# Two graph layers with residual layer norms, using two-level Winograd products

A Trainium2 kernel in Tile, and a series of changes to it. Each change is traced through the code, then its result is given.

The kernel walks 64 graphs in 32 pairs; pass j runs layer 0 of pair j and layer 1 of pair j - 1, and a tail finishes the last pair. The layers' products are split by one or two levels of Winograd sums into 128-row matmuls that accumulate in four pairs of PSUM banks, and the `py` and `pu` pairs swap roles after each pass but the first. Vector, scalar and GpSimd work is either issued directly or queued in ranked chains, which `tick` issues when a modelled engine time `free` comes within `room` of a modelled `clock`, and which `flush` issues at once. `InOrder` and `mm` keep each engine's instructions in program order, and Tile adds the waits between engines and hands out slots at first writes. Except for the last pair, scores are turned and broadcast through DRAM for the softmax over 256 nodes, and results leave on the sync queue.

## The reference

~~~python
import numpy as np
import jax
import jax.numpy as jnp
def _softmax(x, axis=-1):
    return jax.nn.softmax(x, axis=axis)
def _gelu(x):
    return jax.nn.gelu(x, approximate=True)
def _silu(x):
    return jax.nn.silu(x)
def _sigmoid(x):
    return jax.nn.sigmoid(x)
def _layernorm(x, axis=-1, eps=1e-5):
    m = jnp.mean(x, axis=axis, keepdims=True)
    v = jnp.var(x, axis=axis, keepdims=True)
    return (x - m) / jnp.sqrt(v + eps)
def _scatter_add(tgt, idx, src, axis=0):
    return tgt.at[idx].add(src)
def _segment_sum(src, seg, n):
    return jax.ops.segment_sum(src, seg, n)
kernel_name = 'mk_adj_resnorm_d2_adj_512_bfedf4'
def setup_inputs(seed: int = 0):
    np.random.seed(seed)
    _w = jnp.asarray
    def _rec_inputs():
        import jax
        import jax.numpy as jnp
        _gk = jax.random.key(seed)
        x = -0.0003929 + 0.9999 * jax.random.normal(jax.random.fold_in(_gk, 1), (64, 256, 512), jnp.float32)
        _a = jax.random.bernoulli(jax.random.fold_in(_gk, 2), 0.125, (64, 256, 256))
        _a = jnp.logical_or(_a, jnp.swapaxes(_a, -1, -2))
        _a = jnp.logical_or(_a, jnp.eye(256, dtype=bool))
        _af = _a.astype(jnp.float32)
        _af = _af * jax.random.uniform(jax.random.fold_in(_gk, 3), (64, 256, 256), jnp.float32, 0.05, 1)
        adj = _af
        _nm = jnp.ones((64, 256), dtype=bool)
        nodemask = jnp.where(_nm, 1.0, 0.0).astype(jnp.float32)
        return x, adj, nodemask
    x, adj, nodemask = _rec_inputs()
    def _L0_gnn_setup():
        import jax, jax.numpy as jnp
        import numpy as np
        EPS = 1e-06
        key = jax.random.key(seed)
        k1, k2, k3 = jax.random.split(key, 3)
        B, N, F, O = (8, 4096, 512, 512)
        x = jax.random.normal(k1, (B, N, F), dtype=jnp.float32)
        adj = jax.random.uniform(k2, (B, N, N), dtype=jnp.float32)
        W = jax.random.normal(k3, (O, 2 * F), dtype=jnp.float32) * (1.0 / np.sqrt(2 * F))
        return {'x': x, 'adj': adj, 'W': W}
    _L0_gnn_all = _L0_gnn_setup()
    _L0_gnn_in = {k: v for k, v in _L0_gnn_all.items() if k in ('W', )}
    del _L0_gnn_all
    def _L1_gnn_setup():
        import jax, jax.numpy as jnp
        import numpy as np
        B, N, IN_DIM, ATT_DIM = (2, 8192, 512, 512)
        key = jax.random.key(seed)
        k1, k2, k3, k4 = jax.random.split(key, 4)
        X = jax.random.normal(k1, (B, N, IN_DIM), dtype=jnp.float32)
        adj = jax.random.uniform(k2, (B, N, N), dtype=jnp.float32)
        mask = jnp.ones((B, N), dtype=jnp.float32)
        Wqk = jax.random.normal(k3, (IN_DIM, 2 * ATT_DIM), dtype=jnp.float32) / np.sqrt(IN_DIM)
        Wv = jax.random.normal(k4, (IN_DIM, IN_DIM), dtype=jnp.float32) / np.sqrt(IN_DIM)
        return {'X': X, 'adj': adj, 'mask': mask, 'Wqk': Wqk, 'Wv': Wv}
    _L1_gnn_all = _L1_gnn_setup()
    _L1_gnn_in = {k: v for k, v in _L1_gnn_all.items() if k in ('Wqk', 'Wv', )}
    del _L1_gnn_all
    return {
        "x": x,
        "adj": adj,
        "nodemask": nodemask,
        "L0_gnn_W": _L0_gnn_in["W"],
        "L1_gnn_Wqk": _L1_gnn_in["Wqk"],
        "L1_gnn_Wv": _L1_gnn_in["Wv"],
    }
def reference(x, adj, nodemask, L0_gnn_W, L1_gnn_Wqk, L1_gnn_Wv):
    import jax
    import jax.numpy as jnp
    def _L0_gnn_ref(x, adj, W):
        import jax, jax.numpy as jnp
        import numpy as np
        EPS = 1e-06
        deg = jnp.sum(adj, axis=-1, keepdims=True)
        agg = jnp.einsum('bij,bjf->bif', adj, x) / jnp.maximum(deg, EPS)
        cat = jnp.concatenate([x, agg], axis=2)
        out = jnp.einsum('bnf,of->bno', cat, W)
        return jax.nn.relu(out)
    def _L1_gnn_ref(X, adj, mask, Wqk, Wv):
        import jax, jax.numpy as jnp
        import numpy as np
        B, N, IN_DIM, ATT_DIM = (2, 8192, 512, 512)
        qk = X @ Wqk
        q, k = jnp.split(qk, 2, axis=-1)
        v = X @ Wv
        att_dim = q.shape[-1]
        inv_scale = 1.0 / jnp.sqrt(jnp.float32(att_dim))
        k_m = k * mask[:, :, None]
        agg = jnp.einsum('bij,bjd->bid', adj, k_m)
        w = inv_scale * mask * jnp.einsum('bid,bid->bi', q, agg)
        L = jax.nn.softmax(w, axis=1)[:, :, None] * v
        return L
    x = _layernorm(x + _L0_gnn_ref(x, adj, L0_gnn_W), axis=-1)
    x = _layernorm(x + _L1_gnn_ref(x, adj, nodemask, L1_gnn_Wqk, L1_gnn_Wv), axis=-1)
    return x
~~~

## The kernel

This version passes the check below.

~~~python
from collections import deque
from contextlib import ExitStack
import concourse.bass as bass
import concourse.tile as tile
from concourse import mybir
from concourse._compat import with_exitstack
from concourse.masks import make_identity
F32 = mybir.dt.float32
BF16 = mybir.dt.bfloat16
AF = mybir.ActivationFunctionType
OP = mybir.AluOpType
AX = mybir.AxisListType
P = 128
Q = 32
DEG_EPS = 1e-6
LN_EPS = 1e-5
A11, A21, A12, A22 = ((u, v) for u in range(2) for v in range(2))
S1, S2, S3, S4 = range(4)
class Side:
    def __init__(self, pool, name):
        self.pool, self.name = pool, name
        self.a = pool.tile([P, 2, 2, 2, 2, P], F32, name=name)
        self.s = self.i = None
    def open_sums(self):
        self.s = self.pool.tile([P, 2, 4, 2, P], F32, name=self.name + "_s")
        self.i = self.pool.tile([P, 4, 3, P], F32, name=self.name + "_i")
    def block(self, s, ks):
        return self.s[:, ks, s] if isinstance(s, int) else self.a[:, ks, s[0], :, s[1]]
    def chunk(self, s, k, e):
        return self.s[:, k, s, e] if isinstance(s, int) else self.a[:, k, s[0], e, s[1]]
    def first_row(self, k, e):
        return self.a[:, k, :, e, 0]
class InOrder:
    def __init__(self, tc, engine, clock, cost):
        self.tc, self.engine, self.clock, self.cost, self.free = tc, engine, clock, cost, 0.0
    def __getattr__(self, name):
        def do(out, *args, **kwargs):
            size = 1
            for n in out.shape[1:]:
                size *= n
            self.free = max(self.free, self.clock[0]) + self.cost(name, size)
            return self.tc.keep_in_program_order(getattr(self.engine, name)(out, *args, **kwargs))
        return do
@with_exitstack
def resnorm_kernel(
    ctx: ExitStack,
    tc: tile.TileContext,
    x: bass.AP,
    x_t: bass.AP,
    adj: bass.AP,
    adj_t: bass.AP,
    mask_t: bass.AP,
    w_t: bass.AP,
    wqk_t: bass.AP,
    wv: bass.AP,
    out: bass.AP,
):
    nc = tc.nc
    B, N, F = x.shape
    A = wqk_t.shape[0] // 2
    NT, NF, NA = N // P, F // P, A // P
    H, HF = NF // 2, F // 2
    NP = B // 2
    assert NT == 2 and NF == 4 and B % 2 == 0
    inv_scale = 1.0 / float(A) ** 0.5
    nc.scalar.preload_act_table_set("natural_log_exp_and_others")
    const = ctx.enter_context(tc.tile_pool(name="const", bufs=1))
    pool = ctx.enter_context(tc.tile_pool(name="pool", bufs=1))
    small = ctx.enter_context(tc.tile_pool(name="small", bufs=4))
    psum = ctx.enter_context(tc.tile_pool(name="psum", bufs=1, space=bass.MemoryType.PSUM))
    dram = ctx.enter_context(tc.tile_pool(name="dram", bufs=2, space=bass.MemoryType.DRAM))
    banks = [[psum.tile([P, F], F32, name=f"bank{2 * n + k}") for k in range(2)] for n in range(4)]
    (adjs, rows, xs, Xs, rdegs, sumsA, sumsM, owns, ys, zs, aggs, vs, x1Ts, scores, columns, rows_d, rows_w,
     probs) = ({} for _ in range(18))
    clock, chains = [0.0], []
    vec = InOrder(tc, nc.vector, clock, lambda name, n: 0.07 + n / 960)
    act = InOrder(tc, nc.scalar, clock,
                  lambda name, n: 0.07 + n / 1200 if name == "copy" else 0.2 + n / 1000)
    gp = InOrder(tc, nc.gpsimd, clock, lambda name, n: 0.0)
    room = {vec: 0.6, act: 0.6}
    def queue(rank, name, *steps):
        chains.append((rank, name, [clock[0]], deque(steps)))
        chains.sort(key=lambda c: c[0])
    def step(chain):
        _, _, ready, steps = chain
        eng, work = steps.popleft()
        work()
        ready[0] = eng.free + 0.3 if steps and steps[0][0] is not eng else 0.0
        if not steps:
            chains.remove(chain)
    def tick():
        while True:
            for c in list(chains):
                if c[2][0] <= clock[0] and c[3][0][0].free <= clock[0] + room[c[3][0][0]]:
                    step(c)
                    break
            else:
                return
    def flush(*names):
        while True:
            c = next((c for c in chains if not names or c[1] in names), None)
            if not c:
                return
            step(c)
    def run(order, **units):
        for name in order.split():
            units[name].pop(0)()
    places = [None]
    def mm(ps, a, b, start=False):
        tc.keep_in_program_order(nc.tensor.matmul(ps, a, b, start=start, stop=True, skip_group_check=True))
        clock[0] += 0.86 if ps.shape[-1] == F else 0.43
    def first(out, in_):
        return tc.keep_in_program_order(nc.sync.dma_start(out, in_))
    send = first
    def load_adj(j):
        adjs[j] = pool.tile([P, 2, NT, N], F32, name="adj", bufs=2)
        for k in range(2):
            first(adjs[j][:, k], adj_t[2 * j + k].rearrange("(t p) i -> p t i", p=P))
    def load_rows(j):
        rows[j] = pool.tile([P, 2 * NT * F], F32, name="turn")[:, :2 * NT * N].rearrange(
            "p (k t n) -> p k t n", k=2, t=NT)
        for k in range(2):
            first(rows[j][:, k], adj[2 * j + k].rearrange("(t p) j -> p t j", p=P))
    def load_x(j):
        xs[j] = pool.tile([P, 2, NT, F], F32, name="x")
        for k in range(2):
            first(xs[j][:, k], x[2 * j + k].rearrange("(t p) f -> p t f", p=P))
    def load_xT(j):
        Xs[j] = Side(pool, "xT")
        for k in range(2):
            first(Xs[j].a[:, k].rearrange("p h e t n -> p (h e) (t n)"),
                   x_t[2 * j + k].rearrange("(c p) n -> p c n", p=P))
    w0 = const.tile([P, 2 * NF, F], F32, name="w0")
    w1 = const.tile([P, 2 * NF, F], F32, name="w1")
    setup = ExitStack()
    sp = setup.enter_context(tc.tile_pool(name="setup", bufs=1))
    wqk = sp.tile([P, 2 * NA, F], F32, name="wqk")
    for a in range(NA):
        src = wqk_t.rearrange("(h a p) f -> a p h f", p=P, h=2)[a]
        first(wqk.rearrange("p (h a) f -> a p h f", h=2)[a], src)
    w0_of = w_t.rearrange("(k h p) o -> k p h o", p=P, h=H)
    for k in (0, 2):
        first(w0[:, k * H:(k + 1) * H, :], w0_of[k])
    load_xT(0)
    for k in (3, 1):
        first(w0[:, k * H:(k + 1) * H, :], w0_of[k])
    load_adj(0)
    load_rows(0)
    load_x(0)
    mask_sb = const.tile([P, B, NT], F32, name="mask_sb")
    first(mask_sb, mask_t)
    first(w1[:, NF:, :], wv.rearrange("(c p) o -> p c o", p=P))
    ident = const.tile([P, P], F32, name="ident")
    make_identity(nc, ident)
    eps = const.tile([P, 1], F32, name="eps")
    vec.memset(eps, LN_EPS)
    wide = [const.tile([P, Q], F32, name=f"wide{k}") for k in (0, 1)]
    for w in wide:
        vec.memset(w, 0.0)
    ones = const.tile([1, P], BF16, name="ones")
    vec.memset(ones, 1.0)
    def fill(pair):
        for k in range(2):
            mm(pair[k].rearrange("p (a n) -> p a n", n=P), ones,
               ones[:, None, :].to_broadcast([1, F // P, P]), start=True)
    for pair in banks:
        fill(pair)
    def weight_product(c, ps):
        def unit(a):
            def go():
                mm(ps, wqk[:, a, c * P:(c + 1) * P], wqk[:, NA + a, :], start=(a == 0))
                if a == NA - 1:
                    act.copy(w1[:, c, :], ps)
                tick()
            return go
        return [unit(a) for a in range(NA)]
    def weight_sums(w, name, do):
        b11, b21, b12, b22 = (w[:, k * H:(k + 1) * H, :] for k in range(4))
        t1, t2, t4 = (const.tile([P, H, F], F32, name=f"{name}{k}") for k in (1, 2, 4))
        it = const.tile([P, 3, 3, HF], F32, name=f"{name}i")
        sides = {"B22": b22, "T2": t2, "T3": b12, "T4": t4}
        sub = lambda *args: do(lambda: vec.tensor_sub(*args))
        sub(t1, b12, b11)
        sub(t2, b22, t1)
        sub(b12, b22, b12)
        sub(t4, b21, t2)
        both = w[:, :NF, :].rearrange("p (h e) f -> p h e f", h=2)
        for b, k in ((both, slice(0, 2)), (t1[:, None], slice(2, 3))):
            c11, c12, c21, c22 = (b[:, :, e, h * HF:(h + 1) * HF] for e in range(2) for h in range(2))
            i1, i2, i4 = (it[:, r, k] for r in range(3))
            sub(i1, c12, c11)
            sub(i2, c22, i1)
            sub(c12, c22, c12)
            sub(i4, c21, i2)
        for n, (p, b) in enumerate((("P1", b11), ("P2", b21), ("P5", t1))):
            sides[p] = {"B11": b[:, 0, :HF], "B21": b[:, 1, :HF], "B22": b[:, 1, HF:], "T3": b[:, 0, HF:],
                        "T1": it[:, 0, n], "T2": it[:, 1, n], "T4": it[:, 2, n]}
        return sides
    def outer_sums(X, eng, ks=slice(0, 2)):
        if X.s is None:
            X.open_sums()
        a = lambda s: X.block(s, ks)
        return [(eng, lambda: eng.tensor_add(a(S1), a(A21), a(A22))),
                (eng, lambda: eng.tensor_sub(a(S2), a(S1), a(A11))),
                (eng, lambda: eng.tensor_sub(a(S3), a(A11), a(A21))),
                (eng, lambda: eng.tensor_sub(a(S4), a(A12), a(S2)))]
    def run_now(steps):
        for _, work in steps:
            work()
    def inner_sums(X, eng, part):
        if X.s is None:
            X.open_sums()
        ks, b = ((slice(0, 2), X.first_row), (slice(2, 3), lambda k, e: X.s[:, k, S1:S1 + 1, e]))[part]
        a11, a12, a21, a22 = (b(k, e) for k in range(2) for e in range(2))
        i = [X.i[:, r, ks] for r in range(4)]
        for to, op, c, d in ((i[0], OP.add, a21, a22), (i[1], OP.subtract, i[0], a11),
                             (i[2], OP.subtract, a11, a21), (i[3], OP.subtract, a12, i[1])):
            eng.tensor_tensor(to, c, d, op=op)
    def adj_sums(j):
        a, s = adjs[j], pool.tile([P, 4, 2, P], F32, name="sa", bufs=2)
        a11, a21, a12, a22 = (a[:, :, t, h * P:(h + 1) * P] for t in range(2) for h in range(2))
        gp.tensor_add(s[:, 0], a21, a22)
        gp.tensor_sub(s[:, 1], s[:, 0], a11)
        gp.tensor_sub(s[:, 2], a11, a21)
        gp.tensor_sub(s[:, 3], a12, s[:, 1])
        return {"A11": a11, "A12": a12, "A22": a22, "S1": s[:, 0], "S2": s[:, 1], "S3": s[:, 2], "S4": s[:, 3]}
    def mask_adj(j):
        def mask(k, t):
            act.activation(adjs[j][:, k, t], adjs[j][:, k, t], AF.Copy,
                           scale=mask_sb[:, 2 * j + k, t:t + 1])
        queue(4, "mask", *[(act, lambda k=k, t=t: mask(k, t)) for k in range(2) for t in range(NT)])
    def degrees(j):
        deg = small.tile([P, 2, NT], F32, name="deg")
        rdeg = rdegs[j] = small.tile([P, 2, NT], F32, name="rdeg")
        r = rows.pop(j)
        def degree(k, t):
            act.activation(r[:, k, t], r[:, k, t], AF.Copy, accum_out=deg[:, k, t:t + 1])
        def invert():
            vec.tensor_scalar(rdeg, deg, DEG_EPS, None, op0=OP.max)
            vec.reciprocal(rdeg, rdeg)
        queue(2, "degrees", *[(act, lambda k=k, t=t: degree(k, t)) for k in range(2) for t in range(NT)],
              (vec, invert))
    def inner(p, X, sides, w, q, done=lambda fifth: None):
        n, block = {"P1": (0, A11), "P2": (1, A12), "P5": (2, S1)}[p]
        b = sides[p]
        s = lambda r: X.i[:, r, n]
        lo, hi = w[:, :HF], w[:, HF:]
        fifth = []
        def first_two():
            mm(hi, s(0), b["T1"], start=True)
            mm(lo, X.chunk(block, 0, 0), b["B11"])
            act.copy(q[0][:, :HF], lo)
            tick()
        def second():
            mm(lo, s(1), b["T2"])
            act.copy(q[0][:, HF:], lo)
            tick()
        def third():
            mm(lo, s(2), b["T3"])
            act.copy(q[1].rearrange("p (h f) -> p h f", h=2),
                           lo[:, None, :].to_broadcast([P, 2, HF]))
            fifth.append(small.tile([P, HF], F32, name="fifth", bufs=3))
            act.copy(fifth[0], hi)
            mm(q[0][:, :HF], X.chunk(block, 0, 1), b["B21"])
            tick()
        def last_two():
            mm(q[1][:, :HF], X.chunk(block, 1, 1), b["T4"])
            mm(q[0][:, HF:], s(3), b["B22"])
            if p != "P2":
                for k in range(2):
                    vec.tensor_add(q[k][:, HF:], q[k][:, HF:], fifth[0])
            done(fifth[0])
            tick()
        return [first_two, second, third, last_two]
    def add_fifth(to, fifth):
        return vec.tensor_add(to, to, fifth[:, None, :].to_broadcast([P, 2, HF]))
    def outer(ps, k, X, slot, b, done=None):
        def unit(e):
            def go():
                mm(ps[k], X.chunk(slot, k, e), b[:, e])
                if e == H - 1 and done:
                    done(k)
                tick()
            return go
        return [unit(e) for e in range(H)]
    def sums_T(val):
        b11, b12, b21, b22 = (val[:, :, t, h * HF:(h + 1) * HF] for t in range(NT) for h in range(2))
        tv = pool.tile([P, 4, 2, HF], F32, name="tv")
        t1, t2, t3, t4 = (tv[:, r] for r in range(4))
        vec.tensor_sub(t1, b12, b11)
        vec.tensor_sub(t2, b22, t1)
        vec.tensor_sub(t3, b22, b12)
        vec.tensor_sub(t4, b21, t2)
        return {"B11": b11, "B21": b21, "B22": b22, "T1": t1, "T2": t2, "T3": t3, "T4": t4}
    def gather(a, w, dst, u, p5, p2):
        r11, r12, r21, r22 = (dst[:, :, t, h * HF:(h + 1) * HF] for t in range(NT) for h in range(2))
        def twice(ps, s, b, start=True):
            for k in range(2):
                mm(ps[:, k * HF:(k + 1) * HF], a[s][:, k], w[b][:, k], start=start and k == 0)
        def of(ps):
            return ps.rearrange("p (k f) -> p k f", k=2)
        def u1():
            twice(u, "A11", "B11")
            act.copy(r11, of(u))
            tick()
        def g2():
            twice(p2, "A12", "B21")
            vec.tensor_add(r11, of(p2), r11)
            tick()
        def g5():
            twice(p5, "S1", "T1")
            tick()
        def u2():
            twice(u, "S2", "T2", start=False)
            act.copy(r12, of(u))
            tick()
        def u3():
            twice(u, "S3", "T3", start=False)
            act.copy(r22, of(u))
            vec.tensor_add(r22, of(p5), r22)
            tick()
        def g3():
            twice(p5, "S4", "B22", start=False)
            vec.tensor_add(r12, of(p5), r12)
            tick()
        def u4():
            twice(u, "A22", "T4", start=False)
            act.copy(r21, of(u))
            tick()
        return dict(a=[u1], b=[g2], c=[g5], d=[u2], e=[u3], f=[g3], g=[u4])
    def layer_norm(src, mv, n):
        rstd, shift = (small.tile([P, n], F32, name=x) for x in ("rstd", "shift"))
        def stats(t):
            st = small.tile([P, 6], F32, name="st")
            vec.bn_stats(st, src[:, t])
            vec.bn_aggr(mv[:, t], st)
        def factor():
            act.activation(rstd, mv[:, :, 1], AF.Ln, bias=eps)
            act.activation(rstd, rstd, AF.Exp, scale=-0.5)
        def shifts():
            vec.scalar_tensor_tensor(shift, mv[:, :, 0], -1.0, rstd, op0=OP.mult, op1=OP.mult)
        def scale(t):
            act.activation(src[:, t], src[:, t], AF.Identity, bias=shift[:, t:t + 1], scale=rstd[:, t:t + 1])
        return [(vec, lambda t=t: stats(t)) for t in range(n)], [(act, factor), (vec, shifts)] + [
            (act, lambda t=t: scale(t)) for t in range(n)]
    def norm0(j):
        own, z, rdeg = owns[j], zs.pop(j), rdegs.pop(j)
        x1Ts[j] = Side(pool, "x1T")
        sq = []
        def scaled(k, t):
            o = own[:, k, t]
            vec.scalar_tensor_tensor(o, z[:, k, t], rdeg[:, k, t:t + 1], o, op0=OP.mult, op1=OP.add)
        def residual(k, t):
            o = own[:, k, t]
            vec.scalar_tensor_tensor(o, o, 0.0, xs[j][:, k, t], op0=OP.max, op1=OP.add)
        def turn(k, t):
            if not sq:
                sq.append(pool.tile([P, 2 * NT * F], F32, name="turn").rearrange(
                    "p (b k c t q) -> p b k c t q", b=P // Q, k=2, c=NF, t=NT))
            vec.transpose(sq[0][:, :, k, :, t].rearrange("p b c q -> p c b q"), own[:, k, t])
        def place(r):
            to = x1Ts[j].a.rearrange("f k h e t (a q) -> f (k h e t) a q", q=Q)
            for n in r:
                a, b = n // (P // Q), n % (P // Q)
                send(to[b * Q:(b + 1) * Q, :, a],
                     sq[0][a * Q:(a + 1) * Q, b].rearrange("p k c t q -> p (k c t) q"))
        places[0] = place
        for k in range(2):
            mv = small.tile([P, NT, 2], F32, name="mv")
            stats, scale = layer_norm(own[:, k], mv, NT)
            work = []
            for t in range(NT):
                work += [(vec, lambda k=k, t=t: scaled(k, t)), (vec, lambda k=k, t=t: residual(k, t)), stats[t]]
            turns = [(vec, lambda k=k, t=t: turn(k, t)) for t in range(NT)] if j < NP - 1 else []
            queue(1, "norm", *work, *scale, *turns)
    def scale_scores(j, to):
        vec.scalar_tensor_tensor(to, scores.pop(j), inv_scale, mask_sb[:, 2 * j:2 * j + 2, :],
                                       op0=OP.mult, op1=OP.mult)
    def send_scores(j):
        w = columns[j] = wide[j % 2]
        scale_scores(j, w[:, :2 * NT].rearrange("p (k t) -> p k t", k=2))
        turned = small.tile([P, Q], F32, name="turned", bufs=2)
        vec.transpose(turned, w)
        d = rows_d[j] = dram.tile([P, Q], F32, name="d")
        send(d, turned)
    def fetch_scores(j):
        row = rows_w[j] = small.tile([P, P // Q, 2 * NT * Q], F32, name="row", bufs=1)
        d = rows_d.pop(j).rearrange("(a c) q -> a c q", c=Q)[:, :2 * NT, :]
        send(row, d.rearrange("a c q -> a (c q)").partition_broadcast(P))
    def softmax(j):
        w, row = columns.pop(j), rows_w.pop(j)
        top, total = (small.tile([P, 2], F32, name=x) for x in ("top", "total"))
        rk = row.rearrange("p a (k c) -> p k a c", k=2)
        p = probs[j] = small.tile([P, 2, NT], F32, name="probs", bufs=2)
        def exp(k):
            act.activation(rk[:, k], rk[:, k], AF.Exp, bias=top[:, k:k + 1], accum_out=total[:, k:k + 1])
            act.activation(p[:, k], w[:, k * NT:(k + 1) * NT], AF.Exp, bias=top[:, k:k + 1])
        def divide():
            vec.reciprocal(total, total)
            vec.tensor_tensor(p, p, total[:, :, None].to_broadcast([P, 2, NT]), op=OP.mult)
            finish(j)
        queue(0, "softmax", (vec, lambda: vec.reduce_max(top, rk, axis=AX.XY, negate=True)),
              (act, lambda: exp(0)), (act, lambda: exp(1)), (vec, divide))
    def finish(j):
        v, x1 = vs[j], owns.pop(j)
        def add(k, t):
            vec.scalar_tensor_tensor(x1[:, k, t], v[k][:, t], probs[j][:, k, t:t + 1], x1[:, k, t],
                                     op0=OP.mult, op1=OP.add)
        def last(k, scale):
            scale()
            first(out[2 * j + k].rearrange("(t p) f -> p t f", p=P), x1[:, k])
        queue(0, "adds", *[(vec, lambda k=k, t=t: add(k, t)) for k in range(2) for t in range(NT)])
        for k in range(2):
            mv = small.tile([P, NT, 2], F32, name="mv")
            stats, scale = layer_norm(x1[:, k], mv, NT)
            queue(3, "finish", *stats, *scale[:-1], (act, lambda k=k, scale=scale: last(k, scale[-1][1])))
    def turn_last(X, x1, k, ps):
        for t in range(NT):
            for c in range(NF):
                tc.keep_in_program_order(
                    nc.tensor.transpose(ps[t][:, c * P:(c + 1) * P], x1[:, k, t, c * P:(c + 1) * P], ident))
            copy = act.copy if t else vec.tensor_copy
            copy(X.a[:, k, :, :, t].rearrange("p h e m -> p (h e) m"), ps[t].rearrange("p (c m) -> p c m", c=NF))
    def softmax_last(j, k, w, ps):
        wr = ps[0][:1, :N]
        for t in range(NT):
            tc.keep_in_program_order(nc.tensor.transpose(wr[:, t * P:(t + 1) * P], w[:, k, t:t + 1], ident))
        top = small.tile([1, 1], F32, name="top1", bufs=2)
        vec.reduce_max(top, wr, axis=AX.X, negate=True)
        e = small.tile([P, HF], F32, name="fifth", bufs=3)[:1]
        total = small.tile([1, 1], F32, name="total1", bufs=2)
        act.activation(e, wr, AF.Exp, bias=top, accum_out=total)
        vec.reciprocal(total, total)
        vec.tensor_scalar(e, e, total, None, op0=OP.mult)
        for t in range(NT):
            tc.keep_in_program_order(
                nc.tensor.transpose(ps[1][:, t:t + 1], e[:, t * P:(t + 1) * P], ident[:1, :1]))
        vec.tensor_copy(probs[j][:, k], ps[1][:, :NT])
    def layer0(j, o, u, y):
        own, yt = owns[j], ys[j]
        def after_p1(fifth):
            for k in range(2):
                act.copy(own[:, k, 0], u[k])
        def after_p2(fifth):
            for k in range(2):
                vec.tensor_add(own[:, k, 0], o[k], own[:, k, 0])
            add_fifth(own[:, :, 0, HF:], fifth)
        def after_p6(k):
            act.copy(yt[:, k, 0], u[k])
        def after_p7(k):
            act.copy(yt[:, k, 1], u[k])
            vec.tensor_add(yt[:, k, 1], y[k], yt[:, k, 1])
        def after_p4(k):
            act.copy(own[:, k, 1], u[k])
        def after_p3(k):
            vec.tensor_add(yt[:, k, 0], y[k], yt[:, k, 0])
        def after_p5(fifth):
            pass
        return after_p1, after_p2, after_p3, after_p4, after_p5, after_p6, after_p7
    def layer1(j, q, o, u, y):
        agg = aggs[j]
        sc = scores[j] = small.tile([P, 2, NT], F32, name="scores", bufs=3)
        def dot(a, k, t):
            vec.scalar_tensor_tensor(a, a, 1.0, agg[:, k, t], op0=OP.mult, op1=OP.mult,
                                           accum_out=sc[:, k, t:t + 1])
        def after_p1(fifth):
            for k in range(2):
                act.copy(q[:, k], u[k])
        def after_p2(fifth):
            for k in range(2):
                vec.tensor_add(q[:, k], o[k], q[:, k])
            add_fifth(q[:, :, HF:], fifth)
        def after_p6(k):
            act.copy(vs[j][k][:, 0], u[k])
        def after_p7(k):
            act.copy(vs[j][k][:, 1], u[k])
        def after_p5(fifth):
            for k in range(2):
                vec.tensor_add(vs[j][k][:, 1], y[k], vs[j][k][:, 1])
        def after_agg():
            for k in range(2):
                dot(q[:, k], k, 0)
        def after_p4(k):
            dot(u[k], k, 1)
        def after_p3(k):
            vec.tensor_add(vs[j][k][:, 0], y[k], vs[j][k][:, 0])
        return after_p1, after_p2, after_p3, after_p4, after_p5, after_p6, after_p7, after_agg
    def pairs(ps, X, slot, b, done):
        return outer(ps, 0, X, slot, b, done) + outer(ps, 1, X, slot, b, done)
    wp = banks[2]
    run("m m m m n n n n", m=weight_product(0, wp[0]), n=weight_product(1, wp[1]))
    W0 = weight_sums(w0, "t0_", lambda work: work())
    run_now(outer_sums(Xs[0], vec))
    inner_sums(Xs[0], gp, 0)
    inner_sums(Xs[0], gp, 1)
    sumsA[0] = adj_sums(0)
    degrees(0)
    W1 = None
    pu, py, pf, pw = banks
    open1 = None
    late = None
    for j in range(NP):
        if j == 1:
            setup.close()
            late = ctx.enter_context(tc.tile_pool(name="late", bufs=1))
            W1 = weight_sums(w1, "t1_", lambda work: queue(9, "w1", (vec, work)))
        X = Xs.pop(j)
        flush("finish")
        owns[j] = pool.tile([P, 2, NT, F], F32, name="own", bufs=3)
        if j > 0:
            load_adj(j)
            sumsA[j] = adj_sums(j)
        u, y, o = pf, py, pu
        ys[j] = pool.tile([P, 2, NT, F], F32, name="y")
        a1, a2, a3, a4, a5, a6, a7 = layer0(j, o, u, y)
        i = inner("P1", X, W0, pw[0], u, a1)
        k = inner("P5", X, W0, pw[1], y, a5)
        m = inner("P2", X, W0, pw[0], o, a2)
        p, q = pairs(u, X, S2, W0["T2"], a6), pairs(u, X, S3, W0["T3"], a7)
        r, s = pairs(y, X, S4, W0["B22"], a3), pairs(u, X, A22, W0["T4"], a4)
        if j == 0:
            f = weight_product(2, pu[0]) + weight_product(3, pu[1])
            run("i f k f i f k f i f k i f k f f", i=i, k=k, f=f)
        elif j == 1:
            run("i k i k i k i k", i=i, k=k)
            flush("norm")
            places[0](range(16))
        else:
            run("i f k", i=i, k=k, f=open1)
            send_scores(j - 2)
            run("i f k", i=i, k=k, f=open1)
            flush("norm")
            fetch_scores(j - 2)
            places[0](range(16))
            run("i f k i f k", i=i, k=k, f=open1)
        if j > 0:
            flush("mask")
            sumsM[j - 1] = adj_sums(j - 1)
            load_x(j)
            if j + 1 < NP:
                load_rows(j + 1)
        if j > 1:
            softmax(j - 2)
        run("m p p m p p m q q q q m", m=m, p=p, q=q)
        if j > 0:
            Y = x1Ts.pop(j - 1)
            inner_sums(Y, gp, 0)
            queue(1, "sums", *outer_sums(Y, vec), (vec, lambda: inner_sums(Y, gp, 1)))
        run("r r r r", r=r)
        T = sums_T(ys[j])
        flush("w1")
        if 0 < j < NP - 1:
            degrees(j + 1)
        zs[j] = pool.tile([P, 2, NT, F], F32, name="z")
        g = gather(sumsA.pop(j), T, zs[j], pw[1], y[1], y[0])
        def load_next():
            if j == NP - 1:
                return
            load_xT(j + 1)
            if j == 0:
                load_rows(1)
                degrees(1)
            run_now(outer_sums(Xs[j + 1], gp))
            inner_sums(Xs[j + 1], gp, 0)
            inner_sums(Xs[j + 1], gp, 1)
        if j == 0:
            run("s s a b s c d s", s=s, **g)
            load_next()
            run("e g f", **g)
        else:
            u2, o2, y2 = o, pf, y
            aggs[j - 1] = late.tile([P, 2, NT, F], F32, name="agg")
            b1, b2, b3, b4, b5, b6, b7, b8 = layer1(j - 1, ys[j][:, :, 0], o2, u2, y2)
            jj = inner("P1", Y, W1, pw[0], u2, b1)
            k = inner("P2", Y, W1, y[0], o2, b2)
            run("s s j a b s j c d s", s=s, j=jj, **g)
            load_next()
            run("j e k j g k f", j=jj, k=k, **g)
        flush("softmax", "adds", "sums", "degrees")
        if j > 0:
            vs[j - 1] = [late.tile([P, NT, F], F32, name="v", bufs=2) for _ in range(2)]
            T = sums_T(owns[j - 1])
            g = gather(sumsM.pop(j - 1), T, aggs[j - 1], pw[0], o2[1], o2[0])
            h, q = pairs(u2, Y, S2, W1["T2"], b6), pairs(u2, Y, S3, W1["T3"], b7)
            n = inner("P5", Y, W1, pw[1], y2, b5)
            p, open1 = pairs(u2, Y, A22, W1["T4"], b4), pairs(y2, Y, S4, W1["B22"], b3)
            run("k h h n k", k=k, h=h, n=n)
            norm0(j)
            mask_adj(j)
            run("h h a n b q d q n c q e q p n g p f p", h=h, n=n, q=q, p=p, **g)
            b8()
            run("p", p=p)
            py, pu = pu, py
        else:
            norm0(0)
            mask_adj(0)
            flush("norm")
    j = NP - 1
    X = x1Ts[j]
    run("f f f f", f=open1)
    send_scores(j - 1)
    fetch_scores(j - 1)
    flush()
    sumsM[j] = adj_sums(j)
    T = sums_T(owns[j])
    for k in range(2):
        turn_last(X, owns[j], k, (pf, pw)[k])
        run_now(outer_sums(X, vec, slice(k, k + 1)))
    inner_sums(X, gp, 0)
    inner_sums(X, gp, 1)
    softmax(j - 1)
    for pair in (pf, pw):
        fill(pair)
    u, o, y = pf, pu, py
    aggs[j] = late.tile([P, 2, NT, F], F32, name="agg")
    q = pool.tile([P, 2, NT, F], F32, name="y")[:, :, 0]
    b1, b2, b3, b4, b5, b6, b7, b8 = layer1(j, q, o, u, y)
    g = gather(sumsM.pop(j), T, aggs[j], pw[0], o[1], o[0])
    run("i a i b i c i d e f g", i=inner("P1", X, W1, pw[1], u, b1), **g)
    flush()
    vs[j] = [late.tile([P, NT, F], F32, name="v", bufs=2) for _ in range(2)]
    h, q = pairs(u, X, S2, W1["T2"], b6), pairs(u, X, S3, W1["T3"], b7)
    run("m h i h m h i h m q i q m q q i", m=inner("P2", X, W1, pw[1], o, b2), h=h, q=q,
        i=inner("P5", X, W1, pw[0], y, b5))
    b8()
    run("h h h h", h=pairs(u, X, A22, W1["T4"], b4))
    w = small.tile([P, 2, NT], F32, name="w", bufs=1)
    scale_scores(j, w)
    run("h h h h", h=pairs(y, X, S4, W1["B22"], b3))
    probs[j] = small.tile([P, 2, NT], F32, name="probs", bufs=2)
    for k in range(2):
        softmax_last(j, k, w, (pw, pu)[k])
    finish(j)
    flush()
def kernel(x, adj, nodemask, L0_gnn_W, L1_gnn_Wqk, L1_gnn_Wv):
    import numpy as np
    import concourse.bacc as bacc
    from concourse.bass_utils import run_bass_kernel_spmd
    B, N, F = x.shape
    nc = bacc.Bacc("TRN2", target_bir_lowering=False, num_devices=1, dynamic_dma_scratch_size=1024)
    given = {
        "x": np.ascontiguousarray(x),
        "x_t": np.ascontiguousarray(np.transpose(x, (0, 2, 1))),
        "adj": np.ascontiguousarray(adj),
        "adj_t": np.ascontiguousarray(np.transpose(adj, (0, 2, 1))),
        "mask_t": np.ascontiguousarray(np.transpose(np.reshape(nodemask, (B, N // P, P)), (2, 0, 1))),
        "w_t": np.ascontiguousarray(np.transpose(L0_gnn_W)),
        "wqk_t": np.ascontiguousarray(np.transpose(L1_gnn_Wqk)),
        "wv": np.ascontiguousarray(L1_gnn_Wv),
    }
    args = [nc.dram_tensor(n, a.shape, mybir.dt.from_np(a.dtype), kind="ExternalInput").ap()
            for n, a in given.items()]
    args.append(nc.dram_tensor("out", (B, N, F), F32, kind="ExternalOutput").ap())
    with tile.TileContext(nc) as tc:
        resnorm_kernel(tc, *args)
    r = run_bass_kernel_spmd(nc, [given], core_ids=[0])
    return r.results[0]["out"]
~~~

## The check

Each version is built for the chip and then run in the instruction-level simulator with its race detector on. The run must end, and the outputs must be finite and agree with the reference within bounds. A version can fail by a data race (a PSUM bank conflict among them), a semaphore race, a deadlock, NaN or inf, wrong values, a read of memory that it has not written, or a refusal by the build. The simulator fills memory that was never written with NaN and refuses most reads of bytes that still belong to an earlier tile. Tile gives a tile its slot at its first write; tiles of one tag take their slots in the order in which the code first writes them, while other ready work may be reordered; a deadlock over slots is found when the kernel is built.

## Change 1, to the kernel above

~~~diff
--- before.py
+++ after.py
@@ -77,7 +77,7 @@
     act = InOrder(tc, nc.scalar, clock,
                   lambda name, n: 0.07 + n / 1200 if name == "copy" else 0.2 + n / 1000)
     gp = InOrder(tc, nc.gpsimd, clock, lambda name, n: 0.0)
-    room = {vec: 0.6, act: 0.6}
+    room = {vec: 0.4, act: 0.3}
     def queue(rank, name, *steps):
         chains.append((rank, name, [clock[0]], deque(steps)))
         chains.sort(key=lambda c: c[0])
@@ -238,7 +238,7 @@
         def invert():
             vec.tensor_scalar(rdeg, deg, DEG_EPS, None, op0=OP.max)
             vec.reciprocal(rdeg, rdeg)
-        queue(2, "degrees", *[(act, lambda k=k, t=t: degree(k, t)) for k in range(2) for t in range(NT)],
+        queue(3, "degrees", *[(act, lambda k=k, t=t: degree(k, t)) for k in range(2) for t in range(NT)],
               (vec, invert))
     def inner(p, X, sides, w, q, done=lambda fifth: None):
         n, block = {"P1": (0, A11), "P2": (1, A12), "P5": (2, S1)}[p]
@@ -404,16 +404,18 @@
     def finish(j):
         v, x1 = vs[j], owns.pop(j)
         def add(k, t):
-            vec.scalar_tensor_tensor(x1[:, k, t], v[k][:, t], probs[j][:, k, t:t + 1], x1[:, k, t],
+            vec.scalar_tensor_tensor(v[k][:, t], v[k][:, t], probs[j][:, k, t:t + 1], x1[:, k, t],
                                      op0=OP.mult, op1=OP.add)
         def last(k, scale):
             scale()
-            first(out[2 * j + k].rearrange("(t p) f -> p t f", p=P), x1[:, k])
-        queue(0, "adds", *[(vec, lambda k=k, t=t: add(k, t)) for k in range(2) for t in range(NT)])
+            first(out[2 * j + k].rearrange("(t p) f -> p t f", p=P), v[k])
         for k in range(2):
             mv = small.tile([P, NT, 2], F32, name="mv")
-            stats, scale = layer_norm(x1[:, k], mv, NT)
-            queue(3, "finish", *stats, *scale[:-1], (act, lambda k=k, scale=scale: last(k, scale[-1][1])))
+            stats, scale = layer_norm(v[k], mv, NT)
+            work = []
+            for t in range(NT):
+                work += [(vec, lambda k=k, t=t: add(k, t)), stats[t]]
+            queue(2, "finish", *work, *scale[:-1], (act, lambda k=k, scale=scale: last(k, scale[-1][1])))
     def turn_last(X, x1, k, ps):
         for t in range(NT):
             for c in range(NF):
@@ -505,7 +507,6 @@
             late = ctx.enter_context(tc.tile_pool(name="late", bufs=1))
             W1 = weight_sums(w1, "t1_", lambda work: queue(9, "w1", (vec, work)))
         X = Xs.pop(j)
-        flush("finish")
         owns[j] = pool.tile([P, 2, NT, F], F32, name="own", bufs=3)
         if j > 0:
             load_adj(j)
@@ -526,36 +527,44 @@
             flush("norm")
             places[0](range(16))
         else:
-            run("i f k", i=i, k=k, f=open1)
+            run("f i f k", i=i, k=k, f=open1)
+            flush("norm")
+            places[0](range(2))
             send_scores(j - 2)
-            run("i f k", i=i, k=k, f=open1)
-            flush("norm")
+            places[0](range(2, 5))
             fetch_scores(j - 2)
-            places[0](range(16))
-            run("i f k i f k", i=i, k=k, f=open1)
+            places[0](range(5, 16))
+            run("i f k f i f k i f k", i=i, k=k, f=open1)
         if j > 0:
             flush("mask")
             sumsM[j - 1] = adj_sums(j - 1)
             load_x(j)
             if j + 1 < NP:
                 load_rows(j + 1)
+        run("m p p m", m=m, p=p)
         if j > 1:
             softmax(j - 2)
-        run("m p p m p p m q q q q m", m=m, p=p, q=q)
+        run("p p m q q q q m", m=m, p=p, q=q)
         if j > 0:
             Y = x1Ts.pop(j - 1)
             inner_sums(Y, gp, 0)
             queue(1, "sums", *outer_sums(Y, vec), (vec, lambda: inner_sums(Y, gp, 1)))
         run("r r r r", r=r)
         T = sums_T(ys[j])
-        flush("w1")
         if 0 < j < NP - 1:
             degrees(j + 1)
         zs[j] = pool.tile([P, 2, NT, F], F32, name="z")
         g = gather(sumsA.pop(j), T, zs[j], pw[1], y[1], y[0])
-        def load_next():
-            if j == NP - 1:
-                return
+        if j == 0:
+            run("s s a b s c d s e g f", s=s, **g)
+        else:
+            u2, o2, y2 = o, pf, y
+            aggs[j - 1] = late.tile([P, 2, NT, F], F32, name="agg")
+            b1, b2, b3, b4, b5, b6, b7, b8 = layer1(j - 1, ys[j][:, :, 0], o2, u2, y2)
+            jj = inner("P1", Y, W1, pw[0], u2, b1)
+            k = inner("P2", Y, W1, y[0], o2, b2)
+            run("s s j a b s j c d s j e k j g k f", s=s, j=jj, k=k, **g)
+        if j + 1 < NP:
             load_xT(j + 1)
             if j == 0:
                 load_rows(1)
@@ -563,33 +572,19 @@
             run_now(outer_sums(Xs[j + 1], gp))
             inner_sums(Xs[j + 1], gp, 0)
             inner_sums(Xs[j + 1], gp, 1)
-        if j == 0:
-            run("s s a b s c d s", s=s, **g)
-            load_next()
-            run("e g f", **g)
-        else:
-            u2, o2, y2 = o, pf, y
-            aggs[j - 1] = late.tile([P, 2, NT, F], F32, name="agg")
-            b1, b2, b3, b4, b5, b6, b7, b8 = layer1(j - 1, ys[j][:, :, 0], o2, u2, y2)
-            jj = inner("P1", Y, W1, pw[0], u2, b1)
-            k = inner("P2", Y, W1, y[0], o2, b2)
-            run("s s j a b s j c d s", s=s, j=jj, **g)
-            load_next()
-            run("j e k j g k f", j=jj, k=k, **g)
-        flush("softmax", "adds", "sums", "degrees")
+        flush("finish", "sums", "degrees", "w1")
         if j > 0:
             vs[j - 1] = [late.tile([P, NT, F], F32, name="v", bufs=2) for _ in range(2)]
             T = sums_T(owns[j - 1])
             g = gather(sumsM.pop(j - 1), T, aggs[j - 1], pw[0], o2[1], o2[0])
             h, q = pairs(u2, Y, S2, W1["T2"], b6), pairs(u2, Y, S3, W1["T3"], b7)
             n = inner("P5", Y, W1, pw[1], y2, b5)
-            p, open1 = pairs(u2, Y, A22, W1["T4"], b4), pairs(y2, Y, S4, W1["B22"], b3)
+            open1 = pairs(u2, Y, A22, W1["T4"], b4) + pairs(y2, Y, S4, W1["B22"], b3)
             run("k h h n k", k=k, h=h, n=n)
             norm0(j)
             mask_adj(j)
-            run("h h a n b q d q n c q e q p n g p f p", h=h, n=n, q=q, p=p, **g)
+            run("h h a n b q d q n c q e q p n g p f", h=h, n=n, q=q, p=open1, **g)
             b8()
-            run("p", p=p)
             py, pu = pu, py
         else:
             norm0(0)
@@ -597,7 +592,7 @@
             flush("norm")
     j = NP - 1
     X = x1Ts[j]
-    run("f f f f", f=open1)
+    run("f f f f f f", f=open1)
     send_scores(j - 1)
     fetch_scores(j - 1)
     flush()
~~~

The change spreads the `open1` matmuls into the next pass, makes `finish` work in place in `v`, lowers `room`, moves the next loads later and rearranges the flushes. Two things are to be checked: whether `softmax(j - 2)` has queued its "finish" chains before the flush that precedes the first write of `vs[j - 1]`, and whether every `after_p4` dot is issued before `send_scores` and before P5 reuses those banks.

`divide`, the last step of the `softmax(j - 2)` chain, queues the "finish" chains, and `softmax(j - 2)` stands under `if j > 1`. The units left in `open1` and `send_scores` are also first reached in pass 2, where "f i f k" issues both leftover P4 units and their dot before `send_scores` and before P5's first unit. Neither place is reached in pass 1, where the order breaks.

`flush("w1")` now follows "s s j a b s j c d s j e k j g k f", whose `j` units are P1 with `W1`. `weight_sums` queues 12 rank-9 chains; the first four cost 1.14 each, and the fifth is the first to write `it`, the tile `t1_i`. Pass 0's `flush("norm")` leaves `vec.free` 8.7 past the clock. Up to the first `j` unit the clock gains 21.1, while direct vector work takes 8.0, one rank-1 "sums" step 0.6, four "w1" steps 4.5 and idle gaps 0.4. `vec.free` is then still 1.2 ahead, beyond the 0.4 of `room`, so the fifth is not issued. `mm(hi, s(0), b["T1"], start=True)` reads `it[:, 0, 0]`, which nothing has written.

Verdict: it reads memory that it has not written, or goes out of bounds.

Result: the version read memory that it had not written, or went out of bounds.

~~~text
RuntimeError: Attempt to read data for sbuf tensor t1_i_368 (id: 56) accessed memory that's uninitialized
~~~

## Change 2, to the kernel above

~~~diff
--- before.py
+++ after.py
@@ -553,9 +553,16 @@
             degrees(j + 1)
         zs[j] = pool.tile([P, 2, NT, F], F32, name="z")
         g = gather(sumsA.pop(j), T, zs[j], pw[1], y[1], y[0])
-        def load_next():
-            if j == NP - 1:
-                return
+        if j == 0:
+            run("s s a b s c d s e g f", s=s, **g)
+        else:
+            u2, o2, y2 = o, pf, y
+            aggs[j - 1] = late.tile([P, 2, NT, F], F32, name="agg")
+            b1, b2, b3, b4, b5, b6, b7, b8 = layer1(j - 1, ys[j][:, :, 0], o2, u2, y2)
+            jj = inner("P1", Y, W1, pw[0], u2, b1)
+            k = inner("P2", Y, W1, y[0], o2, b2)
+            run("s s j a b s j c d s j e k j g k f", s=s, j=jj, k=k, **g)
+        if j + 1 < NP:
             load_xT(j + 1)
             if j == 0:
                 load_rows(1)
@@ -563,19 +570,6 @@
             run_now(outer_sums(Xs[j + 1], gp))
             inner_sums(Xs[j + 1], gp, 0)
             inner_sums(Xs[j + 1], gp, 1)
-        if j == 0:
-            run("s s a b s c d s", s=s, **g)
-            load_next()
-            run("e g f", **g)
-        else:
-            u2, o2, y2 = o, pf, y
-            aggs[j - 1] = late.tile([P, 2, NT, F], F32, name="agg")
-            b1, b2, b3, b4, b5, b6, b7, b8 = layer1(j - 1, ys[j][:, :, 0], o2, u2, y2)
-            jj = inner("P1", Y, W1, pw[0], u2, b1)
-            k = inner("P2", Y, W1, y[0], o2, b2)
-            run("s s j a b s j c d s", s=s, j=jj, **g)
-            load_next()
-            run("j e k j g k f", j=jj, k=k, **g)
         flush("softmax", "adds", "sums", "degrees")
         if j > 0:
             vs[j - 1] = [late.tile([P, NT, F], F32, name="v", bufs=2) for _ in range(2)]
~~~

The change removes `load_next` and issues its loads and GpSimd sums after the whole run that holds layer 0's gather, no longer inside it. Two things are to be checked: whether every read of the old `xT`, `xT_s` and `xT_i` tiles is issued before the next pair first writes their slots, and whether the "turn" slot passes from `degrees(0)` to `load_rows(1)` to `norm0(0)` with each user's reads issued first.

The tags `xT`, `xT_s` and `xT_i` have one slot each. Layer 0 reads them in the units of P1, P5, P2 and of `p`, `q`, `r` and `s`. All but `s` are used up before `sums_T(ys[j])`. Both new run strings, "s s a b s c d s e g f" and "s s j a b s j c d s j e k j g k f", hold all four `s`; their `j` and `k` units read `x1T`, another tag. `load_xT(j + 1)` and the GpSimd sums stand after these runs, so every old read is issued before the first new write. The guard `j + 1 < NP` skips the same last pass.

`degrees(0)` is the only chain queued when pass 0 begins. Its four `act` steps cost 0.456 each, and the first `run` advances the clock 12.9 against 4.7 of direct scalar copies, so `tick` issues all four there. `load_rows(1)` then takes the "turn" slot and `degrees(1)` is queued. `flush("softmax", "adds", "sums", "degrees")` issues its reads before `norm0(0)` is called, and `turn` creates `sq` only after that. The slot changes hands in order.

Verdict: it passes the check.

Result: the version passed the check.

## Change 3, on top of change 2

~~~diff
--- before.py
+++ after.py
@@ -581,7 +581,7 @@
             run("k h h n k", k=k, h=h, n=n)
             norm0(j)
             mask_adj(j)
-            run("h h a n b q d q n c q e q p n g p f p", h=h, n=n, q=q, p=p, **g)
+            run("h h a n b q d q n c q e q p p n g p f", h=h, n=n, q=q, p=p, **g)
             b8()
             run("p", p=p)
             py, pu = pu, py
~~~

The change moves one unit of `p`, the P4 product in `u2`, ahead of the `n` and `g` units in the unit order of layer 1. Two things are to be checked: whether `after_p7` has copied each half of `u2` before P4 accumulates onto it, and whether all of `agg[:, k, 1]` has been written before the `dot` in `after_p4` reads it.

P7 has four `q` units, two for each k, and the unit with `e == H - 1` calls `after_p7(k)`, which issues `act.copy(vs[j][k][:, 1], u[k])`. In "h h a n b q d q n c q e q p p n g p f" all four `q` stand before the first `p`. Both copies are issued before any P4 matmul, and Tile makes the matmul wait for a copy's read of the same bank. This place holds.

The second `p` is the unit with k = 0, e = 1, so it calls `after_p4(0)`, and `dot(u[k], k, 1)` reads all 512 columns of `agg[:, 0, 1]`. Columns 256 to 511 are `r22`, written by `u3` under key `e`, already issued. Columns 0 to 255 are `r21`, written only by `act.copy(r21, of(u))` in `u4` under key `g`, which stands two units after that `p`.

In pass 1 this is the first `agg` tile of `late`, a pool opened in the room that `setup.close()` took from `wqk`. Half of the row read has not been written by `agg`. A chip would compute a wrong score from it.

Verdict: it reads memory that it has not written, or goes out of bounds.

Result: the version read memory that it had not written, or went out of bounds.

~~~text
RuntimeError: Attempt to read data for sbuf tensor agg_502 (id: 73) accessed memory that's potentially conflicting with
  - wqk_83 (line 137, id: 8)
~~~

## Change 4, on top of change 2

~~~diff
--- before.py
+++ after.py
@@ -77,7 +77,7 @@
     act = InOrder(tc, nc.scalar, clock,
                   lambda name, n: 0.07 + n / 1200 if name == "copy" else 0.2 + n / 1000)
     gp = InOrder(tc, nc.gpsimd, clock, lambda name, n: 0.0)
-    room = {vec: 0.6, act: 0.6}
+    room = {vec: 0.4, act: 0.3}
     def queue(rank, name, *steps):
         chains.append((rank, name, [clock[0]], deque(steps)))
         chains.sort(key=lambda c: c[0])
@@ -97,11 +97,9 @@
             else:
                 return
     def flush(*names):
-        while True:
-            c = next((c for c in chains if not names or c[1] in names), None)
-            if not c:
-                return
-            step(c)
+        for c in list(chains):
+            while c in chains and (not names or c[1] in names):
+                step(c)
     def run(order, **units):
         for name in order.split():
             units[name].pop(0)()
@@ -238,7 +236,7 @@
         def invert():
             vec.tensor_scalar(rdeg, deg, DEG_EPS, None, op0=OP.max)
             vec.reciprocal(rdeg, rdeg)
-        queue(2, "degrees", *[(act, lambda k=k, t=t: degree(k, t)) for k in range(2) for t in range(NT)],
+        queue(3, "degrees", *[(act, lambda k=k, t=t: degree(k, t)) for k in range(2) for t in range(NT)],
               (vec, invert))
     def inner(p, X, sides, w, q, done=lambda fifth: None):
         n, block = {"P1": (0, A11), "P2": (1, A12), "P5": (2, S1)}[p]
@@ -404,16 +402,18 @@
     def finish(j):
         v, x1 = vs[j], owns.pop(j)
         def add(k, t):
-            vec.scalar_tensor_tensor(x1[:, k, t], v[k][:, t], probs[j][:, k, t:t + 1], x1[:, k, t],
+            vec.scalar_tensor_tensor(v[k][:, t], v[k][:, t], probs[j][:, k, t:t + 1], x1[:, k, t],
                                      op0=OP.mult, op1=OP.add)
         def last(k, scale):
             scale()
-            first(out[2 * j + k].rearrange("(t p) f -> p t f", p=P), x1[:, k])
-        queue(0, "adds", *[(vec, lambda k=k, t=t: add(k, t)) for k in range(2) for t in range(NT)])
+            first(out[2 * j + k].rearrange("(t p) f -> p t f", p=P), v[k])
         for k in range(2):
             mv = small.tile([P, NT, 2], F32, name="mv")
-            stats, scale = layer_norm(x1[:, k], mv, NT)
-            queue(3, "finish", *stats, *scale[:-1], (act, lambda k=k, scale=scale: last(k, scale[-1][1])))
+            stats, scale = layer_norm(v[k], mv, NT)
+            work = []
+            for t in range(NT):
+                work += [(vec, lambda k=k, t=t: add(k, t)), stats[t]]
+            queue(2, "finish", *work, *scale[:-1], (act, lambda k=k, scale=scale: last(k, scale[-1][1])))
     def turn_last(X, x1, k, ps):
         for t in range(NT):
             for c in range(NF):
@@ -505,7 +505,6 @@
             late = ctx.enter_context(tc.tile_pool(name="late", bufs=1))
             W1 = weight_sums(w1, "t1_", lambda work: queue(9, "w1", (vec, work)))
         X = Xs.pop(j)
-        flush("finish")
         owns[j] = pool.tile([P, 2, NT, F], F32, name="own", bufs=3)
         if j > 0:
             load_adj(j)
@@ -526,29 +525,30 @@
             flush("norm")
             places[0](range(16))
         else:
-            run("i f k", i=i, k=k, f=open1)
+            run("f i f k", i=i, k=k, f=open1)
+            flush("norm")
+            places[0](range(2))
             send_scores(j - 2)
-            run("i f k", i=i, k=k, f=open1)
-            flush("norm")
+            places[0](range(2, 5))
             fetch_scores(j - 2)
-            places[0](range(16))
-            run("i f k i f k", i=i, k=k, f=open1)
+            places[0](range(5, 16))
+            run("i f k f i f k i f k", i=i, k=k, f=open1)
         if j > 0:
             flush("mask")
             sumsM[j - 1] = adj_sums(j - 1)
             load_x(j)
             if j + 1 < NP:
                 load_rows(j + 1)
+        run("m p p m", m=m, p=p)
         if j > 1:
             softmax(j - 2)
-        run("m p p m p p m q q q q m", m=m, p=p, q=q)
+        run("p p m q q q q m", m=m, p=p, q=q)
         if j > 0:
             Y = x1Ts.pop(j - 1)
             inner_sums(Y, gp, 0)
             queue(1, "sums", *outer_sums(Y, vec), (vec, lambda: inner_sums(Y, gp, 1)))
         run("r r r r", r=r)
         T = sums_T(ys[j])
-        flush("w1")
         if 0 < j < NP - 1:
             degrees(j + 1)
         zs[j] = pool.tile([P, 2, NT, F], F32, name="z")
@@ -570,20 +570,19 @@
             run_now(outer_sums(Xs[j + 1], gp))
             inner_sums(Xs[j + 1], gp, 0)
             inner_sums(Xs[j + 1], gp, 1)
-        flush("softmax", "adds", "sums", "degrees")
+        flush("finish", "sums", "degrees", "w1")
         if j > 0:
             vs[j - 1] = [late.tile([P, NT, F], F32, name="v", bufs=2) for _ in range(2)]
             T = sums_T(owns[j - 1])
             g = gather(sumsM.pop(j - 1), T, aggs[j - 1], pw[0], o2[1], o2[0])
             h, q = pairs(u2, Y, S2, W1["T2"], b6), pairs(u2, Y, S3, W1["T3"], b7)
             n = inner("P5", Y, W1, pw[1], y2, b5)
-            p, open1 = pairs(u2, Y, A22, W1["T4"], b4), pairs(y2, Y, S4, W1["B22"], b3)
+            open1 = pairs(u2, Y, A22, W1["T4"], b4) + pairs(y2, Y, S4, W1["B22"], b3)
             run("k h h n k", k=k, h=h, n=n)
             norm0(j)
             mask_adj(j)
-            run("h h a n b q d q n c q e q p n g p f p", h=h, n=n, q=q, p=p, **g)
+            run("h h a n b q d q n c q e q p n g p f", h=h, n=n, q=q, p=open1, **g)
             b8()
-            run("p", p=p)
             py, pu = pu, py
         else:
             norm0(0)
@@ -591,7 +590,7 @@
             flush("norm")
     j = NP - 1
     X = x1Ts[j]
-    run("f f f f", f=open1)
+    run("f f f f f f", f=open1)
     send_scores(j - 1)
     fetch_scores(j - 1)
     flush()
~~~

The change makes `flush` walk a snapshot of `chains`, lets `finish` work in place in `v`, lowers `room`, spreads `open1` into the next pass and rearranges the flushes. Two things are to be checked: whether the `after_p4` dots are all issued before `send_scores` reads `scores`, and whether the "finish" chains that `softmax(j - 1)` queues after the loop are issued in full before `vs[j]` is first written.

Six `open1` units are left, the first two being P4's for k = 1. "f i f k" issues both, with the dot, before `send_scores`, and "f f f f f f" does so after the loop. This place holds.

After the loop `softmax(j - 1)` queues vec, act, act, vec steps with `vec.free` at least 7.09 past the clock. The fills and "i a i b i c i d e f g" advance 10.75. `reduce_max` goes no earlier than unit `d`, `exp(0)` than `e`, `exp(1)` than `f`, and `divide` is ready no earlier than 10.85. So `divide` runs inside `flush()`, and the two "finish" chains it queues are missing from `list(chains)`.

Three ticks later, in "m h i h", `after_p6(0)` issues `act.copy` into a new `v`. Both `v` slots belong to pair 30, whose `scale` activations are unissued. The copy waits for a slot, the slot for `scale`, and `scale` stands behind the copy on `act`: a circle, found at the build. `flush("w1")` also moved behind P1's read of `t1_i` in pass 1, but that needs a running kernel to show.

Verdict: it deadlocks.

Result: the version deadlocked.

~~~text
DeadlockException: Deadlock detected!
Tile v_12010 (needed by I-12029, InstTensorCopy from kernel.py::42) is waiting for a slot of tag 'v' (without tag= or offset=, a tile's tag is its name) of pool 'late' (bufs=2); all of that tag's slots are held by v_11774, v_11775.
If the tiles on a line above must be live at the same time, raise bufs= for their tag or give some of them another tag.
  line 647, in kernel: with tile.TileContext(nc) as tc:
~~~

## Change 5, to the kernel above

~~~diff
--- before.py
+++ after.py
@@ -505,7 +505,6 @@
             late = ctx.enter_context(tc.tile_pool(name="late", bufs=1))
             W1 = weight_sums(w1, "t1_", lambda work: queue(9, "w1", (vec, work)))
         X = Xs.pop(j)
-        flush("finish")
         owns[j] = pool.tile([P, 2, NT, F], F32, name="own", bufs=3)
         if j > 0:
             load_adj(j)
~~~

The change deletes `flush("finish")` at the head of each pass, so within the loop the "finish" chains advance only through `tick`. Two things are to be checked: whether every access to an `own` tile by its "finish" chain is issued before a later `own` tile first writes that slot, and whether four slots each of `mv`, `rstd` and `shift` suffice for the "finish" and "norm" chains pending together.

`divide` in pass j calls `finish(j - 2)`, and `flush("softmax", "adds", "sums", "degrees")` issues its "adds". The two "finish" chains have six steps each and need 0.74 of `vec` and 3.66 of `act` in all. With `bufs=3` the slot of pair j - 2 goes to `own` of pass j + 1, first written by `after_p1` in the fourth `i` there. From that flush to that unit the clock gains 28.8. Everything else charged in between, the rank-1 "norm" and rank-4 "mask" chains included, is about 19 of `vec` and 14.3 of `act`; the chains that the flush itself can issue add at most 5.2 and 3.1, and each engine switch adds only 0.3. `tick` therefore issues every rank-3 step, with the store in `last`, before `after_p1`.

`small` has `bufs=4`. `finish` and `norm0` each use two `mv`, two `rstd` and two `shift`, in the order finish(j - 2), norm0(j), finish(j - 1). The last is queued from `softmax(j - 1)`, which pass j + 1 calls after that fourth `i` and after its `flush("norm")`. All accesses to the four earlier tiles of each tag are issued by then, so no fifth one is needed.

Verdict: it passes the check.

Result: the version passed the check.

## Change 6, on top of change 2

~~~diff
--- before.py
+++ after.py
@@ -77,7 +77,7 @@
     act = InOrder(tc, nc.scalar, clock,
                   lambda name, n: 0.07 + n / 1200 if name == "copy" else 0.2 + n / 1000)
     gp = InOrder(tc, nc.gpsimd, clock, lambda name, n: 0.0)
-    room = {vec: 0.6, act: 0.6}
+    room = {vec: 0.4, act: 0.3}
     def queue(rank, name, *steps):
         chains.append((rank, name, [clock[0]], deque(steps)))
         chains.sort(key=lambda c: c[0])
@@ -526,22 +526,24 @@
             flush("norm")
             places[0](range(16))
         else:
-            run("i f k", i=i, k=k, f=open1)
+            run("f i f k", i=i, k=k, f=open1)
+            flush("norm")
+            places[0](range(2))
             send_scores(j - 2)
-            run("i f k", i=i, k=k, f=open1)
-            flush("norm")
+            places[0](range(2, 5))
             fetch_scores(j - 2)
-            places[0](range(16))
-            run("i f k i f k", i=i, k=k, f=open1)
+            places[0](range(5, 16))
+            run("i f k f i f k i f k", i=i, k=k, f=open1)
         if j > 0:
             flush("mask")
             sumsM[j - 1] = adj_sums(j - 1)
             load_x(j)
             if j + 1 < NP:
                 load_rows(j + 1)
+        run("m p p m", m=m, p=p)
         if j > 1:
             softmax(j - 2)
-        run("m p p m p p m q q q q m", m=m, p=p, q=q)
+        run("p p m q q q q m", m=m, p=p, q=q)
         if j > 0:
             Y = x1Ts.pop(j - 1)
             inner_sums(Y, gp, 0)
@@ -577,13 +579,12 @@
             g = gather(sumsM.pop(j - 1), T, aggs[j - 1], pw[0], o2[1], o2[0])
             h, q = pairs(u2, Y, S2, W1["T2"], b6), pairs(u2, Y, S3, W1["T3"], b7)
             n = inner("P5", Y, W1, pw[1], y2, b5)
-            p, open1 = pairs(u2, Y, A22, W1["T4"], b4), pairs(y2, Y, S4, W1["B22"], b3)
+            open1 = pairs(u2, Y, A22, W1["T4"], b4) + pairs(y2, Y, S4, W1["B22"], b3)
             run("k h h n k", k=k, h=h, n=n)
             norm0(j)
             mask_adj(j)
-            run("h h a n b q d q n c q e q p n g p f p", h=h, n=n, q=q, p=p, **g)
+            run("h h a n b q d q n c q e q p n g p f", h=h, n=n, q=q, p=open1, **g)
             b8()
-            run("p", p=p)
             py, pu = pu, py
         else:
             norm0(0)
@@ -591,7 +592,7 @@
             flush("norm")
     j = NP - 1
     X = x1Ts[j]
-    run("f f f f", f=open1)
+    run("f f f f f f", f=open1)
     send_scores(j - 1)
     fetch_scores(j - 1)
     flush()
~~~

The change joins the P4 and P3 units into `open1`, runs six of them in the next pass around an earlier `flush("norm")`, splits `places`, queues `softmax` later and lowers `room`. Two things are to be checked: whether the last P4 unit and its dot precede both `send_scores` and P5's first write to that bank pair, and whether all P3 units are issued before P2 writes `o`.

`open1` is P4's four units, then P3's four, and the layer 1 string runs two, so P4's units for k = 1 lead the six left. After `py, pu = pu, py` the old `u2` pair is `y`, P5's output. "f i f k" issues both P4 units, the second with `dot(u[k], k, 1)`; its `i` writes only `pw[0]` and `pf`. Then `k` issues `act.copy(q[0][:, :HF], lo)`, P5's first write there. `send_scores` stands after this run, when all four `scores` columns are written. The same units are the last readers of `A22` in the old `x1T`, and `places[0](range(2))`, which first writes the new one, also follows them.

The old `y2` pair becomes `o`. "i f k f i f k i f k" holds four `f`, exactly P3's units, and with them both `after_p3` additions into `v`. P2's first unit is the `m` of "m p p m", on a later line, so its copy into `o[0]` comes after. The three ranges of `places` cover 16 transfers once, and "f f f f f f" issues the six left after the loop.

Verdict: it passes the check.

Result: the version passed the check.
